# A change to a kernel

A Trainium2 kernel in raw Bass for eight cores. Each change is traced through the code before it is run; then its result is given, and at the end why.

## The inputs

From the reference program:

~~~python
kernel_name = 'mk_audio_tower_d4_tok_audfeat768_r4_a8b6ac'
~~~

The reference program's inputs, by name, type and shape, before any split over the cores:

~~~text
x: float32 [64, 64, 192]
L0_tok_w_down: float32 [192, 96]
L0_tok_b_down: float32 [96]
L0_tok_w_conv: float32 [96, 1, 4]
L0_tok_b_conv: float32 [96]
L0_tok_w_up: float32 [96, 192]
L0_tok_b_up: float32 [192]
L0_attn_in_proj_weight: float32 [576, 192]
L0_attn_in_proj_bias: float32 [576]
L0_attn_logit_scale: float32 [12, 1, 1]
L0_attn_head_scale: float32 [12, 1, 1]
L0_attn_out_w: float32 [192, 192]
L0_attn_out_b: float32 [192]
L0_ffn_gate_w: float32 [192, 8]
L0_ffn_gate_b: float32 [8]
L0_ffn_w1: float32 [8, 192, 768]
L0_ffn_b1: float32 [8, 768]
L0_ffn_w2: float32 [8, 768, 192]
L0_ffn_b2: float32 [8, 192]
L1_attn_qkv_w: float32 [576, 192]
L1_attn_qkv_b: float32 [576]
L1_attn_proj_w: float32 [192, 192]
L1_attn_proj_b: float32 [192]
L1_ffn_Wqk: float32 [192, 384]
L1_ffn_bqk: float32 [384]
L1_ffn_Wv: float32 [3, 192, 64]
L1_ffn_bv: float32 [3, 64]
L1_ffn_conv_w: float32 [64, 1, 3]
L1_ffn_conv_b: float32 [64]
L1_ffn_glob: float32 [4, 64]
L1_ffn_pos_bias: float32 [64, 64]
L1_ffn_Wg1: float32 [192, 32]
L1_ffn_bg1: float32 [32]
L1_ffn_Wg2: float32 [32, 3]
L1_ffn_bg2: float32 [3]
L1_ffn_Wp: float32 [192, 192]
L1_ffn_bp: float32 [192]
L2_attn_W_real: float32 [8, 192, 32]
L2_attn_W_imag: float32 [8, 192, 32]
L2_attn_pw1: float32 [8, 16, 192]
L2_attn_pb1: float32 [8, 16]
L2_attn_pw2: float32 [8, 16]
L2_attn_pb2: float32 [8]
L2_attn_m_real: float32 [8, 64, 32]
L2_attn_m_imag: float32 [8, 64, 32]
L2_attn_values: float32 [8, 64, 192]
L2_attn_gate_w: float32 [8, 1536]
L2_attn_gate_b: float32 [8]
L2_attn_out_w: float32 [192, 192]
L2_attn_out_b: float32 [192]
L2_attn_beta: float32 []
L2_attn_P_real: float32 [32, 32]
L2_attn_P_imag: float32 [32, 32]
L2_attn_C_real: float32 [32, 32]
L2_attn_C_imag: float32 [32, 32]
L2_attn_enc_r_w: float32 [32, 192]
L2_attn_enc_i_w: float32 [32, 192]
L2_attn_r_out_w: float32 [192, 64]
L2_attn_r_out_b: float32 [192]
L2_attn_ew1: float32 [3, 192, 192]
L2_attn_eb1: float32 [3, 192]
L2_attn_eg: float32 [3, 192]
L2_attn_ebt: float32 [3, 192]
L2_attn_ew2: float32 [3, 192, 192]
L2_attn_eb2: float32 [3, 192]
L2_attn_rw1: float32 [16, 192]
L2_attn_rb1: float32 [16]
L2_attn_rw2: float32 [3, 16]
L2_attn_rb2: float32 [3]
L2_ffn_router_w: float32 [8, 192]
L2_ffn_w1: float32 [8, 512, 192]
L2_ffn_w2: float32 [8, 192, 512]
L3_attn_w_qkv: float32 [576, 192]
L3_attn_w_proj: float32 [192, 192]
L3_attn_b_proj: float32 [192]
L3_ffn_router_w: float32 [5, 192]
L3_ffn_router_b: float32 [5]
L3_ffn_gate_w: float32 [5, 192, 256]
L3_ffn_up_w: float32 [5, 192, 256]
L3_ffn_down_w: float32 [5, 256, 192]
~~~

## The kernel

This version passes the check below. Parts that the changes do not touch are left out, as marked.

~~~python
from contextlib import ExitStack
import numpy as np
import concourse.bass as bass
from concourse import mybir
from concourse.alu_op_type import AluOpType as ALU
F32 = mybir.dt.float32
I32 = mybir.dt.int32
ACT = mybir.ActivationFunctionType
AX = mybir.AxisListType
P = 128
D = 192
C = 96
# ... lines 13 to 15 left out
T = TOK // P
# ... lines 17 to 19 left out
HEADS = 12
HP = 32
HW = HEADS * HP
# ... lines 23 to 32 left out
        self.sem = ctx.enter_context(nc.semaphore(name))
        self.primed, self.base = primed, 0
    def after(self, n):
        return self.base + self.primed + n
# ... lines 37 to 42 left out
        self.sem = ctx.enter_context(nc.semaphore(name))
# ... lines 44 to 52 left out
class Core:
# ... lines 54 to 57 left out
        self.T = T
# ... lines 59 to 64 left out
        self.ps = ctx.enter_context(nc.psum_tensor("psum", [P, 8, BANK], F32))
        self.dve = Chain(nc, ctx, "vector_step_done")
    def keep(self, name, shape):
        return self.ctx.enter_context(self.nc.sbuf_tensor(name, shape, F32))
    def buffer(self, mem, name, shape):
        self.buffers += 1
        return mem.enter_context(self.nc.sbuf_tensor(f"{name}_{self.buffers}", shape, F32))
# ... lines 72 to 99 left out
    nc, ps = k.nc, k.ps
# ... lines 101 to 156 left out
class Router:
    def __init__(self, k, L, E, kind, mem, lower=None, top=1, bank=0, own=None):
        self.own = own or k.T
        self.k, self.L, self.E, self.kind, self.lower, self.top, self.bank = k, L, E, kind, lower, top, bank
# ... lines 161 to 171 left out
    def vector(self, dve):
        k, L, E, kind, top = self.k, self.L, self.E, self.kind, self.top
# ... lines 174 to 176 left out
        pair = [P, own, E, E]
        link = lambda ins: k.dve(dve, ins)
# ... lines 179 to 193 left out
        L = L[:, 0:own, :]
# ... lines 195 to 236 left out
    nc, ps = k.nc, k.ps
# ... lines 238 to 342 left out
        sb = lambda name, shape: mem.enter_context(k.nc.sbuf_tensor(f"{tag}_{name}", shape, F32))
# ... lines 344 to 349 left out
        k.T = OWN
# ... lines 351 to 358 left out
        sb = lambda name, shape, kind=F32: mem.enter_context(k.nc.sbuf_tensor(f"f0_{name}", shape, kind))
        self.W, self.prior = sb("chosen", [P, T, FE]), sb("prior_tiles", [P, T + 1, FE])
        self.row, self.row_f, self.product = sb("row", [P, T], I32), sb("row_f", [P, T]), sb("row_product", [P, T, FE])
# ... lines 362 to 365 left out
        link = lambda ins: self.k.dve(dve, ins)
# ... lines 367 to 371 left out
def slot_experts(k, mem, plan, free, w1, w2):
    nc, ps, dram = k.nc, k.ps, k.dram
    sb = lambda name, shape: mem.enter_context(nc.sbuf_tensor(f"f0_{name}", shape, F32))
    RING, YRING = 2, 4
    NF = FF // P
    HALF = NF // 2
# ... lines 378 to 393 left out
    with nc.Block() as block:
# ... lines 395 to 452 left out
        def _(act):
# ... lines 454 to 459 left out
            for s in range(SLOTS):
# ... lines 461 to 464 left out
                for h in range(2):
                    act.wait_ge(hidden_in.sem, hidden_in.after(2 * s + h + 1))
                    cols = slice(h * HALF * P, (h + 1) * HALF * P)
# ... lines 468 to 514 left out
def diagonal_blocks(ps, bank, NJ, L, eng_copy, dst_of, blocks):
    for b in blocks:
        rows = slice(b * L, (b + 1) * L)
        src = ps[rows, bank:bank + NJ, 0:3 * P].rearrange("p j (g m) -> p j g m", m=P)[:, :, :, b * L:(b + 1) * L]
        last = eng_copy(dst_of(rows).rearrange("p (j g) m -> p j g m", j=NJ), src)
    return last
def in_turns(k, depth, step, link=None):
# ... lines 522 to 524 left out
        tiles = [newest - n for n in range(depth)]
# ... lines 526 to 530 left out
    def __init__(self, k, mem, tag, NJ, M, L, values, wo, bo, out_bank=0):
        self.k, self.NJ, self.M, self.L, self.values = k, NJ, M, L, values
        self.wo, self.bo, self.out_bank = wo, bo, out_bank
        sb = lambda name, shape: mem.enter_context(k.nc.sbuf_tensor(f"{tag}_{name}", shape, F32))
        S = self.S = NJ * self.G
        self.SC, self.PT, self.V = sb("scores", [P, 2, S, L]), sb("probs_t", [P, 2, S, P]), sb("values", [P, 2, S * M])
        self.OT, self.stat = sb("out_t", [NJ * M, 2, self.G, P]), sb("row_stat", [P, 2, S])
        self.exped, self.v_staged, self.out_ready = k.count("exped"), k.count("v_staged"), k.count("out_ready")
        self.probs_ready, self.pv_done = k.count("probs_ready", 2), k.count("pv_done", 2)
        self.ot_ready, self.out_added = k.count("ot_ready", 1), k.count("out_added", 1)
# ... lines 541 to 548 left out
        k, L, sc, st = self.k, self.L, self.SC[:, t % 2, :, :], self.stat[:, t % 2, :]
# ... lines 550 to 579 left out
        dst = k.ps[:, self.out_bank + 1, 0:D]
# ... lines 581 to 591 left out
def head_scores(pe, ps, q, kk):
    for g in range(3):
        for j in range(4):
            rows = slice(32 * j, 32 * j + 32)
            cols = slice(g * P, (g + 1) * P)
            last = pe.matmul(ps[:, 4 + j, cols], q[rows, cols], kk[rows, cols], start=True, stop=True)
    return last
def in_stages(k, *stages):
    last = max(lag for lag, _ in stages)
    for n in range(k.T + last):
        for lag, stage in stages:
            if 0 <= n - lag < k.T:
                stage(n - lag)
# ... lines 605 to 623 left out
def note_stats(k, dve, tiles, last=None):
# ... lines 625 to 627 left out
        last = dve.bn_stats(k.stats[:, t, :], k.H[:, t, :])
    k.dve(dve, last)
    for t in tiles:
        last = dve.bn_aggr(k.mv[:, t, :], k.stats[:, t, :])
# ... lines 632 to 654 left out
class InverseRoots:
# ... lines 656 to 658 left out
    def group(self, pool, g):
        k, four = self.k, slice(4 * g, 4 * g + 4)
        pool.wait_ge(self.stats_ready.sem, self.stats_ready.after(g + 1))
        pool.tensor_scalar(k.rstd[:, four], k.mv[:, four, 1], EPS, None, ALU.add).then_inc(self.var_ready.sem, 1)
        pool.wait_ge(self.var_ready.sem, self.var_ready.after(g + 1))
        pool.tensor_tensor(k.rstd[:, four], k.rstd[:, four], k.half[:, 0:4], ALU.pow).then_inc(self.ready.sem, 1)
# ... lines 665 to 677 left out
class CausalValues:
    def __init__(self, k, mem):
        self.k, self.w = k, k.w["f1"]
        sb = lambda name, shape: mem.enter_context(k.nc.sbuf_tensor(f"f1_{name}", shape, F32))
# ... lines 682 to 705 left out
    def values(self, pe, t):
# ... lines 707 to 719 left out
    def scores(self, dve, g):
        link = lambda ins: self.k.dve(dve, ins)
# ... lines 722 to 749 left out
class RoutedTiles:
# ... lines 751 to 753 left out
        sb = lambda name, shape: k.buffer(mem, f"place_{name}", shape)
        self.XR = sb("x_turned", [P, 2, NC, P])
        self.norm = ScaledNorm(k, "t", mem)
        self.best, self.equal, self.scores, self.sums = sb("best", [P, 4]), sb("equal", [P, 4, FE]), sb("scores", [P, 4, FE]), sb("router_sums", [P, FE])
# ... lines 758 to 794 left out
    def choose(self, dve, g):
        k, plan, w = self.k, self.plan, self.k.w["f0"]
        link = lambda ins: k.dve(dve, ins)
# ... lines 798 to 803 left out
        four, scores = slice(4 * g, 4 * g + 4), self.scores[:, :, :]
# ... lines 805 to 828 left out
        dst = k.ps[:, self.RANK_BANK, 4 * FE * g:4 * FE * (g + 1)]
        pe.matmul(dst, k.w["f0"]["before"][:, :], plan.W[:, four, :].rearrange("p t e -> p (t e)"), start=True, stop=False)
        last = pe.matmul(dst, k.ones[:, :], plan.prior[:, four, :].rearrange("p t e -> p (t e)"), start=False, stop=True)
# ... lines 832 to 836 left out
        link = lambda ins: k.dve(dve, ins)
# ... lines 838 to 854 left out
        link = lambda ins: k.dve(dve, ins)
# ... lines 856 to 873 left out
        for dst, of in ((slot_f, plan.shift[:, :]), (limit, counts)):
# ... lines 875 to 893 left out
        sb = lambda name, shape: mem.enter_context(k.nc.sbuf_tensor(f"{tag}_{name}", shape, F32))
        self.xt, self.W = sb("xt", [P, NC, OWN * P]), sb("weights", [P, T, E])
        self.XN, self.XR = sb("xn", [P, 2, D]), None
        self.roots = InverseRoots(k, tag)
# ... lines 898 to 947 left out
def route_tiles(k, tag, W, xt, alongside=()):
    nc, ps = k.nc, k.ps
    E = W.shape[2]
# ... lines 951 to 1005 left out
def rotary_attention(k, then):
    nc, ps = k.nc, k.ps
    w = k.w["a1"]
    B = P // 32
    with ExitStack() as mem:
        sb = lambda name, shape: mem.enter_context(nc.sbuf_tensor(f"a1_{name}", shape, F32))
        XN, XT = sb("xn", [P, 2, D]), sb("xt", [P, 2, NC, P])
        by_cos, by_sin = sb("by_cos", [P, 2, 2 * D]), sb("by_sin", [P, 2, 2 * D])
        QK, QKT = sb("qk", [P, 2 * HEADS, HP]), sb("qk_t", [P, 2, 2 * HEADS, HP])
        PB, PC = sb("probs_blocks", [P, 2, HEADS, P]), sb("probs_t", [P, 2, HEADS, 32])
        V, SC = sb("v", [P, 6, HEADS, HP]), sb("scores", [P, 3, HEADS, 32])
        top, total = sb("top", [P, HEADS]), sb("total", [P, 2, HEADS])
        OT = sb("o_t", [P, 2, 3, P])
# ... lines 1019 to 1023 left out
        qkv_in, v_ready, turned_in = k.count("a_qkv_in"), k.count("a_v_ready"), k.count("a_rotation_parts")
        rotated, qkt_ready = k.count("a_rotated"), k.count("a_qkt_ready")
        scores_in, shifted, exped = k.count("a_scores_in"), k.count("a_shifted"), k.count("a_exped")
        inverse_ready, divided = k.count("a_inverse_ready"), k.count("a_divided")
        probs_turned, probs_ready, pv_in = k.count("a_probs_turned"), k.count("a_probs_ready"), k.count("a_pv_in")
        ot_ready, out_in, added = k.count("a_ot_ready"), k.count("a_out_in"), k.count("a_added")
        heads = lambda x: x.rearrange("p (h d) -> p h d", d=16)
        with nc.Block() as block:
# ... lines 1032 to 1071 left out
            def _(pe):
# ... lines 1073 to 1079 left out
                def qkv(t):
# ... lines 1081 to 1088 left out
                def scores(t):
# ... lines 1090 to 1098 left out
                def values(t):
# ... lines 1100 to 1121 left out
            def _(act):
                def values(t):
# ... lines 1124 to 1126 left out
                    act.copy(V[:, t % 6, :, 0:16], heads(ps[:, 2, 0:D])).then_inc(v_ready.sem, 1)
                def exps(t):
                    act.wait_ge(shifted.sem, shifted.after(t + 1))
                    act.activation(SC[:, t % 3, :, :], SC[:, t % 3, :, :], ACT.Exp, scale=0.25).then_inc(exped.sem, 1)
# ... lines 1131 to 1135 left out
                def spread_out(t):
# ... lines 1137 to 1139 left out
                    act.copy(OT[:, t % 2, :, :], ps[:, 4, 0:3 * P]).then_inc(ot_ready.sem, 1)
                act.wait_ge(zeros_ready.sem, zeros_ready.after(1))
                act.wait_ge(fixed_ready.sem, fixed_ready.after(1))
                def place(t):
                    act.wait_ge(probs_turned.sem, probs_turned.after(t + 1))
# ... lines 1145 to 1149 left out
                    last.then_inc(probs_ready.sem, 1)
# ... lines 1151 to 1153 left out
            def _(dve):
# ... lines 1155 to 1163 left out
                def sums(t):
                    dve.wait_ge(exped.sem, exped.after(t + 1))
# ... lines 1166 to 1168 left out
                    dve.reciprocal(total[:, t % 2, :], total[:, t % 2, :]).then_inc(inverse_ready.sem, 1)
                def turn_probs(t):
                    dve.wait_ge(divided.sem, divided.after(t + 1))
                    if t >= 2:
                        dve.wait_ge(probs_ready.sem, probs_ready.after(t - 1))
                    dve.transpose(PC[:, t % 2, :, :].rearrange("p h n -> p (h n)"), SC[:, t % 3, :, :].rearrange("p h n -> p (h n)")).then_inc(probs_turned.sem, 1)
                def shift(t):
                    dve.wait_ge(scores_in.sem, scores_in.after(t + 1))
                    if t >= 3:
                        dve.wait_ge(probs_turned.sem, probs_turned.after(t - 2))
                    s = ps[:, 3, 0:HEADS * 32].rearrange("p (h m) -> p h m", m=32)
                    k.dve(dve, dve.tensor_reduce(top[:, :], s, AX.X, ALU.max))
                    dve.tensor_tensor(SC[:, t % 3, :, :], s, top[:, :].unsqueeze(2).broadcast_to([P, HEADS, 32]), ALU.subtract).then_inc(shifted.sem, 1)
# ... lines 1182 to 1223 left out
class MemoryFold:
    def __init__(self, k, mem):
        self.k = k
        sb = lambda name, shape: mem.enter_context(k.nc.sbuf_tensor(f"a2_{name}", shape, F32))
# ... lines 1228 to 1259 left out
        k, ps, w = self.k, self.k.ps, self.k.w["a2"]
# ... lines 1261 to 1270 left out
        for bank, name in zip(self.SLOTS_BANKS, ("m1", "m2")):
# ... lines 1272 to 1274 left out
    def keep(self, act):
        ps = self.k.ps
# ... lines 1277 to 1284 left out
        for n, bank in enumerate(self.SLOTS_BANKS):
            for j in range(2):
                rows = slice(64 * j, 64 * j + 64)
                src = ps[rows, bank, :].rearrange("p (g s) -> p g s", g=4)[:, :, rows]
# ... lines 1289 to 1295 left out
def causal_mixture(k, first, fold, roots):
    nc, ps = k.nc, k.ps
    w = k.w["f1"]
    E, HD, B = 3, 64, P // 32
    with ExitStack() as mem:
        sb = lambda name, shape: mem.enter_context(nc.sbuf_tensor(f"f1_{name}", shape, F32))
        xt, VG, W = first.xt, first.VG, first.W
        QK, QC = sb("qk", [P, 3, 4, P]), sb("q_conv", [HD, 2, P])
        SC, PC, PT = sb("scores", [P, 4, E, 32]), sb("probs_t", [P, 2, E, 32]), sb("probs_blocks", [P, 2, E, P])
        top, total, OT = sb("top", [P, E]), sb("total", [P, 2, E]), sb("o_t", [P, 2, 2, P])
# ... lines 1306 to 1309 left out
        scores_in, masked, shifted, exped = k.count("c_scores_in"), k.count("c_masked"), k.count("c_shifted"), k.count("c_exped")
        share_ready, divided, probs_turned, probs_ready = (k.count(f"c_{n}") for n in ("share_ready", "divided", "probs_turned", "probs_ready"))
        pv_in, ot_ready, out_in, added = k.count("c_pv_in"), k.count("c_ot_ready"), k.count("c_out_in"), k.count("c_added")
# ... lines 1313 to 1315 left out
        with nc.Block() as block:
            @block.gpsimd
            def _(pool):
                fold.normalise(pool)
                def divide(t):
                    pool.wait_ge(share_ready.sem, share_ready.after(t + 1))
                    s = SC[:, t % 4, :, :]
                    pool.tensor_tensor(s, s, wide(total[:, t % 2, :]), ALU.mult).then_inc(divided.sem, 1)
                in_stages(k, (0, divide), (4, by_fours(lambda g: roots.group(pool, g) if g < 3 else None)))
            @block.tensor
            def _(pe):
# ... lines 1327 to 1334 left out
                def scores(t):
# ... lines 1336 to 1348 left out
                def values(t):
                    pe.wait_ge(probs_ready.sem, probs_ready.after(t + 1))
                    if t >= 1:
                        pe.wait_ge(ot_ready.sem, ot_ready.after(t))
# ... lines 1353 to 1357 left out
                def project(t):
                    pe.wait_ge(ot_ready.sem, ot_ready.after(t + 1))
# ... lines 1360 to 1367 left out
            def _(act):
                def keep_qk(t):
# ... lines 1370 to 1375 left out
                def exps(t):
                    act.wait_ge(shifted.sem, shifted.after(t + 1))
                    act.activation(SC[:, t % 4, :, :], SC[:, t % 4, :, :], ACT.Exp).then_inc(exped.sem, 1)
                def spread_out(t):
# ... lines 1380 to 1383 left out
                    act.copy(OT[0:HD, t % 2, 1, :], ps[0:HD, pv_bank, P:2 * P]).then_inc(ot_ready.sem, 1)
                def place(t):
                    act.wait_ge(probs_turned.sem, probs_turned.after(t + 1))
# ... lines 1387 to 1391 left out
                    last.then_inc(probs_ready.sem, 1)
# ... lines 1393 to 1397 left out
            def _(dve):
                link = lambda ins: k.dve(dve, ins)
                def convolve(t):
# ... lines 1401 to 1403 left out
                    q, src = QC[:, t % 2, :], QK[0:HD, t % 3, 0, :]
# ... lines 1405 to 1409 left out
                def shift(t):
                    dve.wait_ge(scores_in.sem, scores_in.after(t + 1))
                    if t >= 4:
                        dve.wait_ge(probs_turned.sem, probs_turned.after(t - 3))
# ... lines 1414 to 1417 left out
                    dve.tensor_tensor(sc, sc, wide(top[:, :]), ALU.subtract).then_inc(shifted.sem, 1)
                def shares(t):
                    s = total[:, t % 2, :]
                    dve.wait_ge(exped.sem, exped.after(t + 1))
                    if t >= 2:
                        dve.wait_ge(divided.sem, divided.after(t - 1))
                    link(dve.tensor_reduce(s, SC[:, t % 4, :, :], AX.X, ALU.add))
                    link(dve.reciprocal(s, s))
                    dve.tensor_tensor(s, s, W[:, t, :], ALU.mult).then_inc(share_ready.sem, 1)
                def turn_probs(t):
                    dve.wait_ge(divided.sem, divided.after(t + 1))
                    if t >= 2:
                        dve.wait_ge(probs_ready.sem, probs_ready.after(t - 1))
                    dve.transpose(PC[:, t % 2, :, :].rearrange("p e n -> p (e n)"), SC[:, t % 4, :, :].rearrange("p e n -> p (e n)")).then_inc(probs_turned.sem, 1)
                def add(t):
# ... lines 1433 to 1437 left out
                    if t % 4 == 3:
                        last.then_inc(roots.stats_ready.sem, 1)
                k.dve.start()
                dve.memset(OT[HD:HD + 1, :, 1, :], 1.0)
                dve.memset(PT[:, :, :, :], 0.0).then_inc(fixed_ready.sem, 1)
# ... lines 1443 to 1449 left out
                in_stages(k, (2, shift), (1, convolve), (2, lambda t: choose() if t == 0 else None), (3, shares), (4, turn_probs), (6, add))
# ... lines 1451 to 1454 left out
        for s in (qk_in, qk_ready, conv_ready, scores_in, masked, shifted, exped,
                  share_ready, divided, probs_turned, probs_ready, pv_in, ot_ready, out_in, added):
            s.passed(T)
SINKHORN = 10
def transport_attention(k):
    nc = k.nc
    with ExitStack() as mem:
        sb = lambda name, shape: mem.enter_context(nc.sbuf_tensor(f"a3_{name}", shape, F32))
        wq, wv, wo, bo = (k.w["a3"][n] for n in ("wq", "wv", "wo", "bo"))
        eye, off = sb("eye", [P, 32]), sb("off", [P, 32])
        V, K = sb("v", [P, k.T, HW]), sb("kernel", [P, k.T, HEADS, 32])
# ... lines 1466 to 1469 left out
        Z = sb("z", [P, k.T, HEADS, 32])
# ... lines 1471 to 1473 left out
        with nc.Block() as block:
# ... lines 1475 to 1492 left out
            def _(act):
                def step(new, old):
                    if new is not None:
                        act.wait_ge(a.probs_ready.sem, a.probs_ready.room(new + 1))
                        act.activation(a.SC[:, new % 2, :, :], Z[:, new, :, :], ACT.Exp, scale=0.25).then_inc(a.exped.sem, 1)
# ... lines 1498 to 1505 left out
def transport_kernel(k, mem, Q, K, off):
    nc, ps = k.nc, k.ps
    norm = mem.enter_context(nc.sbuf_tensor("a3_norm", [P, k.T, HEADS], F32))
    QN = mem.enter_context(nc.sbuf_tensor("a3_qn", [P, 2, HW], F32))
    QT = mem.enter_context(nc.sbuf_tensor("a3_qt", [P, 2, HW], F32))
# ... lines 1511 to 1516 left out
    qt_ready = k.count("qt_ready", 2)
# ... lines 1518 to 1520 left out
    with nc.Block() as block:
        @block.scalar
        def _(act):
# ... lines 1524 to 1526 left out
            def step(new, old):
# ... lines 1528 to 1531 left out
                if new is not None:
                    act.wait_ge(qn_turned.sem, qn_turned.after(new + 1))
                    act.copy(QT[:, new % 2, :], ps[:, new % 2, 0:HW]).then_inc(qt_ready.sem, 1)
            in_turns(k, 2, step)
            act.wait_ge(scores_out.sem, scores_out.after(2 * k.T))
            for n in range(k.T):
                part = K[:, n, :, :]
                act.activation(part, part, ACT.Exp, bias=ten[:, :], scale=10.0).then_inc(kernel_ready.sem, 1)
        @block.vector
        def _(dve):
# ... lines 1542 to 1549 left out
            def step(new, old):
                if new is not None:
# ... lines 1552 to 1554 left out
                    dve.tensor_tensor(as3(QN[:, p, :]), as3(Q[:, new, :]),
                                      norm[:, new, :].unsqueeze(2).broadcast_to([P, HEADS, HP]),
# ... lines 1557 to 1562 left out
            for n in range(k.T):
                dve.wait_ge(kernel_ready.sem, kernel_ready.after(n + 1))
                part = K[:, n, :, :]
                dve.tensor_tensor(part, part, off[:, :].unsqueeze(1).broadcast_to([P, HEADS, 32]), ALU.mult)
        @block.tensor
        def _(pe):
            def step(new, old):
                if old is not None:
                    pe.wait_ge(qt_ready.sem, qt_ready.after(old + 1))
                    pe.wait_ge(scores_out.sem, scores_out.room(2 * old + 2))
                    head_scores(pe, ps, QT[:, old % 2, :], QT[:, old % 2, :]).then_inc(scores_in.sem, 1)
                if new is not None:
                    p = new % 2
                    pe.wait_ge(qn_ready.sem, qn_ready.after(new + 1))
                    pe.wait_ge(qt_ready.sem, qt_ready.room(new + 1))
# ... lines 1578 to 1584 left out
    for s in (qn_ready, qn_turned, qt_ready, scores_in):
        s.passed(k.T)
    scores_out.passed(2 * k.T)
def scale_kernel(k, mem, K, Z, eye):
    nc, ps = k.nc, k.ps
    pairs = k.T * HEADS
    full = [P, pairs, 32]
    one = [P, HEADS, 32]
# ... lines 1593 to 1596 left out
    top, top_t = (mem.enter_context(nc.sbuf_tensor(f"a3_{n}", [P, n_top], F32)) for n in ("top", "top_t"))
# ... lines 1598 to 1603 left out
    own = slice(HEADS, 2 * HEADS)
    with nc.Block() as block:
        @block.tensor
        def _(pe):
            for n in range(STEPS):
                src, _ = ends(n)
                pe.wait_ge(scaled.sem, scaled.after(n + 1))
                for h in range(HEADS):
                    for b in range(P // 32):
                        rows = slice(32 * b, 32 * b + 32)
                        last = pe.matmul(ps[rows, 0, h:h + 1], K[rows, 0, h, :], src[rows, h:h + 1], start=True, stop=True)
                last.then_inc(sums_in.sem, 1)
        @block.vector
        def _(dve):
# ... lines 1618 to 1621 left out
            def first_tile(n):
                _, dst = ends(n)
                dve.wait_ge(sums_in.sem, sums_in.after(n + 1))
                dve.reciprocal(dst[:, 0:HEADS], ps[:, 0, 0:HEADS]).then_inc(scaled.sem, 1)
            def second_tile(n):
                src, dst = ends(n)
                along_rows(spread[:, own, :], src[:, own])
# ... lines 1629 to 1659 left out
        def _(pool):
            pool.wait_ge(u_ready.sem, u_ready.after(1))
            pool.tensor_tensor(KU[:, :, :], rows3(K), u[:, :].unsqueeze(2).broadcast_to(full), ALU.mult).then_inc(ku_ready.sem, 1)
    for c in (u_ready, ku_ready):
        c.passed(1)
    sums_in.passed(STEPS)
    scaled.passed(STEPS + 1)
# ... lines 1667 to 1680 stand in the diff
        length2_ready, root_ready, length_ready = k.count("s_length2_ready"), k.count("s_root_ready"), k.count("s_length_ready")
        qn_ready, qn_turned, qt_ready = k.count("s_qn_ready"), k.count("s_qn_turned"), k.count("s_qt_ready")
        scores_in, shifted, probs_turned = k.count("s_scores_in"), k.count("s_shifted"), k.count("s_probs_turned")
        exped, inverse_ready, divided, probs_ready = k.count("s_exped"), k.count("s_inverse_ready"), k.count("s_divided"), k.count("s_probs_ready")
        pv_in, ot_ready = k.count("s_pv_in"), k.count("s_ot_ready")
        heads = lambda x: x.rearrange("p (h d) -> p h d", d=16)
        wide = lambda x: x.unsqueeze(2).broadcast_to([P, HEADS, L])
        group = lambda fn: lambda t: fn(t // 4) if t % 4 == 3 else None
        with nc.Block() as block:
            @block.gpsimd
            def _(pool):
# ... lines 1692 to 1694 left out
                pool.memset(V[0:L, :, :, 0, 16:17], 1.0).then_inc(zeros_ready.sem, 1)
                pool.wait_ge(zeros_ready.sem, zeros_ready.after(2))
                def normalise(t):
                    pool.wait_ge(length_ready.sem, length_ready.after(t // 4 + 1))
                    if t >= 2:
                        pool.wait_ge(qn_turned.sem, qn_turned.after(t - 1))
                    by = length[:, t, :].unsqueeze(2).broadcast_to([P, 2 * HEADS, 16])
# ... lines 1702 to 1708 stand in the diff
            def _(pe):
# ... lines 1710 to 1717 stand in the diff
                    if t >= 1:
                        pe.wait_ge(raw_ready.sem, raw_ready.after(t))
                    for c in range(NC):
                        last = pe.matmul(ps[:, 0, 0:2 * D], xt[:, c, t * P:(t + 1) * P], w["w"][:, c, 0:2 * D], start=(c == 0), stop=(c == NC - 1))
                    last.then_inc(qk_in.sem, 1)
                def turn_qn(t):
# ... lines 1724 to 1731 stand in the diff
                            last = pe.transpose(ps[:, 2 + m, g * P:(g + 1) * P], src, k.ident[:, :])
# ... lines 1733 to 1760 stand in the diff
                        for b in range(P // L):
                            for j in range(4):
                                h, rows = 4 * g + j, slice(L * (j % 2), L * (j % 2) + L)
                                last = pe.matmul(ps[32 * j:32 * j + 32, 1, g * P + b * L:g * P + b * L + L], V[rows, t % VT, b, h // 2, :],
# ... lines 1765 to 1776 stand in the diff
                        act.wait_ge(pv_in.sem, pv_in.after(t - 1))
                    act.copy(PT[:, t % 2, :, :].rearrange("p (m g) n -> p m (g n)", m=2), ps[:, 2:4, 0:3 * P]).then_inc(probs_ready.sem, 1)
                def spread_q(t):
                    act.wait_ge(qn_turned.sem, qn_turned.after(t + 1))
                    if t >= 2:
                        act.wait_ge(scores_in.sem, scores_in.after(t - 1))
                    act.copy(QT[:, t % 2, :, :], ps[:, 2:4, 0:HW]).then_inc(qt_ready.sem, 1)
                def keep_qk(t):
                    act.wait_ge(qk_in.sem, qk_in.after(t + 1))
                    if t >= RAW:
                        act.wait_ge(qn_ready.sem, qn_ready.after(t - RAW + 1))
                    if t >= 2:
                        act.wait_ge(length2_ready.sem, length2_ready.after(t - 1))
                    act.copy(RW[:, t % RAW, :, :], heads(ps[:, 0, 0:2 * D]))
                    act.activation(SQ[:, t % 2, :, :], heads(ps[:, 0, 0:2 * D]), ACT.Square).then_inc(raw_ready.sem, 1)
                def roots(g):
# ... lines 1793 to 1795 left out
                def spread_out(t):
                    act.wait_ge(pv_in.sem, pv_in.after(t + 1))
                    n = P // L
                    for g in range(3):
                        dst = OT[:, g, :].rearrange("p (l n) -> p n l", l=L)[:, n * t:n * t + n, :]
                        last = act.copy(dst, ps[:, 1, g * P:(g + 1) * P].rearrange("p (n l) -> p n l", l=L))
                    last.then_inc(ot_ready.sem, 1)
# ... lines 1803 to 1809 stand in the diff
                def keep_v(t):
                    dve.wait_ge(v_in.sem, v_in.after(t + 1))
                    if t >= VT:
                        dve.wait_ge(pv_in.sem, pv_in.after(t - VT + 1))
                    for half in range(2):
                        for b in range(2):
                            src = ps[b * L:(b + 1) * L, 1, 0:D].rearrange("p (h two d) -> p h two d", two=2, d=16)[:, :, half, :]
                            last = dve.tensor_copy(V[half * L:(half + 1) * L, t % VT, b, :, 0:16], src)
                    last.then_inc(v_ready.sem, 1)
                def sums(t):
# ... lines 1820 to 1835 stand in the diff
                    dve.tensor_reduce(length[:, t, :], SQ[:, t % 2, :, :], AX.X, ALU.add).then_inc(length2_ready.sem, 1)
                def inverse_lengths(g):
                    x = length[:, 4 * g:4 * g + 4, :]
                    dve.wait_ge(root_ready.sem, root_ready.after(g + 1))
                    link(dve.tensor_scalar(x, x, 1e-12, None, ALU.max))
                    link(dve.reciprocal(x, x))
                    q = x[:, :, 0:HEADS]
                    dve.tensor_tensor(q, q, w["log_scale"][:, :].unsqueeze(1).broadcast_to([P, 4, HEADS]), ALU.mult).then_inc(length_ready.sem, 1)
# ... lines 1844 to 1852 left out
                in_stages(k, (8, sums), (2, group(inverse_lengths)), (7, shift), (0, keep_v), (1, lengths))
# ... lines 1854 to 1868 left out
        for s in (v_in, qk_in, v_ready, raw_ready, length2_ready, qn_ready, qn_turned, qt_ready, scores_in, shifted, probs_turned,
                  exped, inverse_ready, divided, probs_ready, pv_in, ot_ready):
# ... lines 1871 to 1874 left out
    with nc.Block() as block:
        @block.tensor
        def _(pe):
# ... lines 1878 to 1884 left out
            in_stages(k, (0, project), (2, lambda t: then.turn(pe, t, added)), (3, lambda t: then.score(pe, t)),
                      (7, by_fours(lambda g: then.rank(pe, g))))
        @block.scalar
        def _(act):
            in_stages(k, (2, lambda t: then.spread(act, t)), (1, by_fours(lambda g: then.norm.root(act, g))), (6, lambda t: then.normalise(act, t)))
        @block.vector
        def _(dve):
# ... lines 1892 to 1901 left out
            in_stages(k, (0, add), (2, by_fours(lambda g: then.norm.invert(dve, g))), (4, by_fours(lambda g: then.choose(dve, g))),
# ... lines 1903 to 1910 left out
        def _(sp):
            each = FE // W2_PARTS
            for n in range(W2_PARTS):
                sp.wait_ge(added.sem, added.after(2 * n + 1))
                part = slice(n * each, (n + 1) * each)
# ... lines 1916 to 1920 left out
def temporal_tokens(k, xt):
    nc, ps = k.nc, k.ps
    FR, B, N = 16, 4, 64
    SPAN = FR * B * N
    H, L = FR // 2, 64
    FRAMES = P * L // TOK
    with ExitStack() as mem:
        sb = lambda name, shape: mem.enter_context(nc.sbuf_tensor(f"tok_{name}", shape, F32))
# ... lines 1929 to 1944 left out
        with nc.Block() as block:
# ... lines 1946 to 1968 left out
            def _(pool):
# ... lines 1970 to 1980 left out
                in_stages(k, (0, normalise))
            @block.tensor
            def _(pe):
# ... lines 1984 to 2013 left out
                in_stages(k, (0, turn), (1, up), (7, turn_x))
            @block.scalar
            def _(act):
# ... lines 2017 to 2036 left out
                in_stages(k, (0, spread_z), (2, by_fours(lambda g: norm.root(act, g))), (7, spread_x))
            @block.vector
            def _(dve):
# ... lines 2040 to 2068 left out
                in_stages(k, (0, add), (1, by_fours(lambda g: norm.invert(dve, g))))
# ... lines 2070 to 2082 left out
QH, QS, QD = 8, 64, 32
# ... lines 2084 to 2087 left out
        sb = lambda name, shape: mem.enter_context(nc.sbuf_tensor(f"a2_{name}", shape, F32))
# ... lines 2089 to 2099 left out
class Templates:
    def __init__(self, k, mem):
        self.k = k
        sb = lambda name, shape: mem.enter_context(k.nc.sbuf_tensor(f"a2_{name}", shape, F32))
# ... lines 2104 to 2107 left out
        self.negated, self.exped = k.landing("beta_negated"), k.landing("beta_exped")
# ... lines 2109 to 2111 left out
    def exp(self, act):
        beta = self.k.w["a2"]["beta"]
        act.wait_ge(self.negated.sem, self.negated.after(1))
        act.activation(beta[:, :], beta[:, :], ACT.Exp).then_inc(self.exped.sem, 1)
    def share(self, dve):
        link, beta = (lambda ins: self.k.dve(dve, ins)), self.k.w["a2"]["beta"]
        dve.wait_ge(self.exped.sem, self.exped.after(1))
# ... lines 2119 to 2121 left out
    def square(self, dve):
        PC = self.k.w["a2"]["pc"]
# ... lines 2124 to 2132 left out
        link, PC, prod, g_ = (lambda ins: self.k.dve(dve, ins)), self.k.w["a2"]["pc"], self.prod, self.g
        dve.wait_ge(self.inverted.sem, self.inverted.after(2))
        both = PC[:, :, :].rearrange("p (x a) d -> p x (a d)", x=2)
# ... lines 2136 to 2144 left out
        link, PC, prod, A4 = (lambda ins: self.k.dve(dve, ins)), self.k.w["a2"]["pc"], self.prod, self.A4
        Pr, Pi, Cr, Ci = (PC[:, n, :] for n in range(4))
        g_re, g_im = self.g[:, 0:1], self.g[:, 1:2]
        X, Y = A4[:, 0, 0, :], A4[:, 0, 1, :]
# ... lines 2149 to 2170 left out
def memory_read(k, mem, H1, p_tok, fold, roots, rotations):
    nc, ps = k.nc, k.ps
    w = k.w["a2"]
    sb = lambda name, shape: mem.enter_context(nc.sbuf_tensor(f"a2_{name}", shape, F32))
# ... lines 2175 to 2179 left out
    inverse_rest, lengths, scores = sb("inverse_rest", [P, T, QH]), sb("lengths", [P, 2, 32]), sb("gate_scores", [P, 2, 32])
# ... lines 2181 to 2189 left out
    gt, lowest, total = sb("gates", [P, 2, QH]), sb("gate_lowest", [P, 2]), sb("gate_total", [P, 4])
# ... lines 2191 to 2200 left out
    with nc.Block() as block:
# ... lines 2202 to 2293 left out
        def _(act):
# ... lines 2295 to 2324 left out
            def exps(t):
# ... lines 2326 to 2329 left out
                act.activation(gt[:, m, :], gt[:, m, :], ACT.Exp, bias=lowest[:, m:m + 1], scale=-1.0,
                               accum_out=total[:, t % 4:t % 4 + 1]).then_inc(gates_exped.sem, 1)
            in_stages(k, (0, parts), (3, spread_attn), (1, square), (3, exps), (3, lambda t: rotations.exp(act) if t == 0 else None), (4, spread_gated))
        @block.vector
        def _(dve):
            link = lambda ins: k.dve(dve, ins)
            k.arrived(dve, "a2")
            for t in range(T):
                dve.wait_ge(roots.ready.sem, roots.ready.after(t // 4 + 1))
# ... lines 2339 to 2379 left out
            def shift(t):
# ... lines 2381 to 2383 left out
                dve.transpose(scores[:, m, :], ps[:, 5, 0:32]).then_inc(scores_turned.sem, 1)
# ... lines 2385 to 2410 left out
def reasoning(k, mem, H1, H2, p_tok, rotations):
    nc, ps = k.nc, k.ps
    w = k.w["a2"]
    sb = lambda name, shape: mem.enter_context(nc.sbuf_tensor(f"a2_{name}", shape, F32))
    NT, GROUPS, K = 4, T // 4, 64
    beta, ENC, AB, QE = w["beta"], w["wenc"], rotations.AB, rotations.QE
    HT, ER, SQ = sb("h1_t", [P, 2, NC, P]), sb("enc_products", [P, T, 3 * K]), sb("enc_squares", [P, T, K])
    CP, QC = sb("coupling", [P, T, 32]), sb("coupling_q", [P, T, 32])
    top, total, change, scale = (sb(n, [P, T]) for n in ("coupling_top", "coupling_total", "p_change", "enc_scale"))
# ... lines 2420 to 2424 left out
    shifted, exped, multiplied = k.count("r_shifted"), k.count("r_exped"), k.count("r_multiplied")
    feats_ready, feats_turned, ft_ready = k.count("r_feats_ready"), k.count("r_feats_turned"), k.count("r_ft_ready")
    reason_in, h2_ready = k.count("r_reason_in"), k.count("r_h2_ready")
    group = lambda fn: lambda t: fn(t // NT) if t % NT == NT - 1 else None
    pair = lambda fn: lambda t: fn(t // 2) if t % 2 else None
    of = lambda g: slice(NT * g, NT * g + NT)
# ... lines 2431 to 2433 left out
    with nc.Block() as block:
# ... lines 2435 to 2482 left out
        def _(act):
# ... lines 2484 to 2491 left out
            def exps(g):
# ... lines 2493 to 2564 left out
def routed_experts(k, mem, H2, ahead):
    nc, ps = k.nc, k.ps
    w = k.w["a2"]
    sb = lambda name, shape: mem.enter_context(nc.sbuf_tensor(f"a2_{name}", shape, F32))
    W1, NR, HALF = KE * D, 16, T // 2
    cut = 2 * D
    HT, X, RI = sb("h2_t", [P, 2, NC, P]), sb("x", [P, T, W1]), sb("router_in", [P, T, NR])
# ... lines 2572 to 2584 left out
    with nc.Block() as block:
# ... lines 2586 to 2628 left out
        def _(act):
# ... lines 2630 to 2643 left out
            def exps(n):
# ... lines 2645 to 2674 left out
        def _(dve):
# ... lines 2676 to 2684 left out
            def scores(n):
# ... lines 2686 to 2767 left out
def build(nc, dram, out):
    with ExitStack() as ctx:
# ... lines 2770 to 2788 left out
        with ExitStack() as mem:
            k.weights(mem, "a2", ("wpz", "wri", "pw2", "pb2", "m1", "m2", "vt", "wout", "wgate", "ob", "gb", "pick",
                                  "pc", "beta", "wenc", "wet", "wr", "blocks", "eye", "w1", "eg", "ebt", "w2", "b2", "rw2", "rb2"))
            fold, roots = MemoryFold(k, mem), InverseRoots(k, "m")
            with ExitStack() as both:
                values = CausalValues(k, both)
# ... lines 2795 to 2825 left out
def expert_rows(w):
    E, F, _ = w.shape
# ... lines 2828 to 2836 left out
def layouts(i):
# ... lines 2838 to 2866 left out
    cols = np.concatenate([head(0), head(2), D + head(0), D + head(2), head(1), D + head(1)])
# ... lines 2868 to 2881 left out
    order = np.arange(8).reshape(4, 2).T.reshape(8)
# ... lines 2883 to 2948 left out
    for core in range(CORES):
# ... lines 2950 to 2955 left out
~~~

## The check

Each version is built for the chip and then run in the instruction-level simulator with its race detector on. The run must end, and the outputs must be finite and agree with the reference within bounds. A version can fail by a data race, a semaphore race, a deadlock, NaN or inf, wrong values, a read of memory that it has not written, or a refusal by the build. The simulator fills memory that was never written with NaN and refuses most reads of bytes that still belong to an earlier tile. The race detector takes semaphore waits and drains, with what follows from them, as order. Queue order serves between TensorE's matmuls and transposes, except in the row-tile case below; on another engine it does not order a compute instruction's write after an earlier compute instruction's read, whatever the distance. It also counts as data races, when nothing orders them, two engines on one PSUM bank and 32-partition quadrant, reads included; two matmuls from different row tiles of one tiling mode into one bank and quadrant; and two Pool instructions in which different Q7 cores both read or both write the same 16 partitions, the cores being counted from each operand's start partition. A wait on an engine's compute instruction covers its earlier compute instructions. Most reads of SBUF or PSUM bytes last written under another tensor's name are refused, padding included.

## Change 1, to the kernel above

~~~diff
--- before.py
+++ after.py
@@ -1667,14 +1667,14 @@
 def cosine_attention(k, outer, xt, XF, plan):
     nc, ps = k.nc, k.ps
     w = k.w["a0"]
-    L, VT, RAW = 64, 12, 8
+    L, VT, RAW, SR = 64, 12, 8, 4
     OT = outer.enter_context(nc.sbuf_tensor("a0_o_t", [P, 3, TOK], F32))
     with ExitStack() as mem:
         sb = lambda name, shape: mem.enter_context(nc.sbuf_tensor(f"a0_{name}", shape, F32))
         V, RW = sb("v", [P, VT, 2, HEADS // 2, HP]), sb("raw", [P, RAW, 2 * HEADS, 16])
         SQ, length = sb("squares", [P, 2, 2 * HEADS, 16]), sb("length", [P, T, 2 * HEADS])
         QN, QT = sb("qn", [P, 2, 2 * HEADS, HP]), sb("q_t", [P, 2, 2, HW])
-        SC, PT = sb("scores", [P, 3, HEADS, L]), sb("probs_t", [P, 2, HEADS // 2, P])
+        SC, PT = sb("scores", [P, SR, HEADS, L]), sb("probs_t", [P, 2, HEADS // 2, P])
         top, total = sb("top", [P, HEADS]), sb("total", [P, 2, HEADS])
         limit_ready, scale_ready, zeros_ready, fixed_ready = k.count("s_limit_ready"), k.count("s_scale_ready"), k.count("s_zeros_ready"), k.count("s_fixed_ready")
         v_in, qk_in, v_ready, raw_ready = k.count("s_v_in"), k.count("s_qk_in"), k.count("s_v_ready"), k.count("s_raw_ready")
@@ -1702,7 +1702,7 @@
                     pool.tensor_tensor(QN[:, t % 2, :, 0:16], RW[:, t % RAW, :, :], by, ALU.mult).then_inc(qn_ready.sem, 1)
                 def divide(t):
                     pool.wait_ge(inverse_ready.sem, inverse_ready.after(t + 1))
-                    s = SC[:, t % 3, :, :]
+                    s = SC[:, t % SR, :, :]
                     pool.tensor_tensor(s, s, wide(total[:, t % 2, :]), ALU.mult).then_inc(divided.sem, 1)
                 in_stages(k, (8, divide), (5, normalise))
             @block.tensor
@@ -1710,8 +1710,8 @@
                 def qkv(t):
                     if t >= 1:
                         pe.wait_ge(v_ready.sem, v_ready.after(t))
-                    if t >= 10:
-                        pe.wait_ge(ot_ready.sem, ot_ready.after(t - 9))
+                    if t >= 11:
+                        pe.wait_ge(ot_ready.sem, ot_ready.after(t - 10))
                     for c in range(NC):
                         last = pe.matmul(ps[:, 1, 0:D], xt[:, c, t * P:(t + 1) * P], w["w"][:, c, 2 * D:3 * D], start=(c == 0), stop=(c == NC - 1))
                     last.then_inc(v_in.sem, 1)
@@ -1724,8 +1724,8 @@
                     pe.wait_ge(qn_ready.sem, qn_ready.after(t + 1))
                     if t >= 1:
                         pe.wait_ge(qt_ready.sem, qt_ready.after(t))
-                    if t >= 3:
-                        pe.wait_ge(probs_ready.sem, probs_ready.after(t - 2))
+                    if t >= 4:
+                        pe.wait_ge(probs_ready.sem, probs_ready.after(t - 3))
                     for m in range(2):
                         for g in range(3):
                             src = QN[:, t % 2, HEADS * m + 4 * g:HEADS * m + 4 * g + 4, :].rearrange("p h d -> p (h d)")
@@ -1733,28 +1733,29 @@
                     last.then_inc(qn_turned.sem, 1)
                 def scores(t):
                     pe.wait_ge(qt_ready.sem, qt_ready.after(t + 1))
-                    if t >= 1:
-                        pe.wait_ge(shifted.sem, shifted.after(t))
-                    for g in range(3):
-                        for b in range(P // L):
-                            for j in range(4):
+                    if t >= 2:
+                        pe.wait_ge(shifted.sem, shifted.after(t - 1))
+                    for order in (((0, 0), (1, 1), (2, 0), (3, 1)), ((1, 0), (0, 1), (3, 0), (2, 1))):
+                        for g in range(3):
+                            for j, b in order:
                                 rows, cols = slice(32 * j, 32 * j + 32), slice(g * P + b * L, g * P + b * L + L)
-                                last = pe.matmul(ps[b * L:(b + 1) * L, 4 + j, g * L:(g + 1) * L], QT[rows, t % 2, 0, cols], QT[rows, t % 2, 1, cols],
+                                out = slice(256 * (j % 2) + g * L, 256 * (j % 2) + (g + 1) * L)
+                                last = pe.matmul(ps[b * L:(b + 1) * L, 4 + 2 * (t % 2) + j // 2, out], QT[rows, t % 2, 0, cols], QT[rows, t % 2, 1, cols],
                                                  start=True, stop=True)
                     last.then_inc(scores_in.sem, 1)
                 def turn_probs(t):
                     pe.wait_ge(divided.sem, divided.after(t + 1))
-                    pe.wait_ge(qt_ready.sem, qt_ready.after(min(t + 3, T)))
+                    pe.wait_ge(qt_ready.sem, qt_ready.after(min(t + 4, T)))
                     if t >= 1:
                         pe.wait_ge(probs_ready.sem, probs_ready.after(t))
                     for m in range(2):
                         for g in range(3):
-                            src = SC[:, t % 3, 6 * m + 2 * g:6 * m + 2 * g + 2, :].rearrange("p h n -> p (h n)")
+                            src = SC[:, t % SR, 6 * m + 2 * g:6 * m + 2 * g + 2, :].rearrange("p h n -> p (h n)")
                             last = pe.transpose(ps[:, 2 + m, g * P:(g + 1) * P], src, k.ident[:, :])
                     last.then_inc(probs_turned.sem, 1)
                 def values(t):
                     pe.wait_ge(probs_ready.sem, probs_ready.after(t + 1))
-                    pe.wait_ge(v_ready.sem, v_ready.after(min(t + 10, T)))
+                    pe.wait_ge(v_ready.sem, v_ready.after(min(t + 11, T)))
                     if t >= 1:
                         pe.wait_ge(ot_ready.sem, ot_ready.after(t))
                     for g in range(3):
@@ -1765,12 +1766,12 @@
                                                  PT[rows, t % 2, h // 2, b * L:(b + 1) * L], start=True, stop=True)
                     last.then_inc(pv_in.sem, 1)
                 k.arrived(pe, "a0")
-                in_stages(k, (7, scores), (6, turn_qn), (0, qkv), (8, turn_probs), (9, values))
+                in_stages(k, (7, scores), (6, turn_qn), (0, qkv), (9, turn_probs), (10, values))
             @block.scalar
             def _(act):
                 def exps(t):
                     act.wait_ge(shifted.sem, shifted.after(t + 1))
-                    act.activation(SC[:, t % 3, :, :], SC[:, t % 3, :, :], ACT.Exp).then_inc(exped.sem, 1)
+                    act.activation(SC[:, t % SR, :, :], SC[:, t % SR, :, :], ACT.Exp).then_inc(exped.sem, 1)
                 def keep_probs(t):
                     act.wait_ge(probs_turned.sem, probs_turned.after(t + 1))
                     if t >= 2:
@@ -1803,7 +1804,7 @@
                 k.arrived(act, "a0")
                 act.wait_ge(limit_ready.sem, limit_ready.after(1))
                 act.activation(w["log_scale"][:, :], w["log_scale"][:, :], ACT.Exp).then_inc(scale_ready.sem, 1)
-                in_stages(k, (10, spread_out), (6, spread_q), (7, exps), (0, keep_qk), (8, keep_probs), (1, group(roots)))
+                in_stages(k, (11, spread_out), (6, spread_q), (7, exps), (0, keep_qk), (9, keep_probs), (1, group(roots)))
             @block.vector
             def _(dve):
                 link = lambda ins: k.dve(dve, ins)
@@ -1820,16 +1821,17 @@
                     dve.wait_ge(exped.sem, exped.after(t + 1))
                     if t >= 2:
                         dve.wait_ge(divided.sem, divided.after(t - 1))
-                    link(dve.tensor_reduce(total[:, t % 2, :], SC[:, t % 3, :, :], AX.X, ALU.add))
+                    link(dve.tensor_reduce(total[:, t % 2, :], SC[:, t % SR, :, :], AX.X, ALU.add))
                     dve.reciprocal(total[:, t % 2, :], total[:, t % 2, :]).then_inc(inverse_ready.sem, 1)
                 def shift(t):
                     dve.wait_ge(scores_in.sem, scores_in.after(t + 1))
-                    if t >= 3:
-                        dve.wait_ge(probs_turned.sem, probs_turned.after(t - 2))
-                    s = ps[:, 4:8, 0:3 * L].rearrange("p j (g n) -> p j g n", n=L)
+                    if t >= SR:
+                        dve.wait_ge(probs_turned.sem, probs_turned.after(t - SR + 1))
+                    pair = ps[:, 4 + 2 * (t % 2):6 + 2 * (t % 2), :].rearrange("p k (i c) -> p (k i) c", i=2)
+                    s = pair[:, :, 0:3 * L].rearrange("p j (g n) -> p j g n", n=L)
                     by_bank = top[:, :].rearrange("p (g j) -> p j g", j=4)
                     link(dve.tensor_reduce(by_bank, s, AX.X, ALU.max))
-                    dst = SC[:, t % 3, :, :].rearrange("p (g j) n -> p j g n", j=4)
+                    dst = SC[:, t % SR, :, :].rearrange("p (g j) n -> p j g n", j=4)
                     dve.tensor_tensor(dst, s, by_bank.unsqueeze(3).broadcast_to([P, 4, 3, L]), ALU.subtract).then_inc(shifted.sem, 1)
                 def lengths(t):
                     dve.wait_ge(raw_ready.sem, raw_ready.after(t + 1))
~~~

### Trace

1. The hunks in order.
 - `L, VT, RAW, SR = 64, 12, 8, 4` and `SC` as `[P, SR, HEADS, L]`: the SBUF score ring goes from 3 to 4 slots, adding 12·64·4 = 3072 bytes per partition.
 - `divide`, `exps`, `sums`, `turn_probs`, `shift`: the `SC` index becomes `t % SR`.
 - `qkv`: the `ot_ready` wait moves from t - 9 at t >= 10 to t - 10 at t >= 11 (bank 1).
 - `turn_qn`: the `probs_ready` wait moves from t - 2 to t - 3 (banks 2, 3).
 - `scores`: the `shifted` wait moves from t to t - 1; outputs go to banks `4 + 2 * (t % 2) + j // 2`, columns `256 * (j % 2) + g * L`; the loop order becomes two passes over (j, b).
 - `turn_probs`: the `qt_ready` bound becomes t + 4. `values`: the `v_ready` bound becomes t + 11.
 - PE lags: `turn_probs` 8→9, `values` 9→10. ACT lags: `spread_out` 10→11, `keep_probs` 8→9.
 - `shift`: the ring wait becomes t - SR + 1, and the PSUM view covers two banks in halves.

2. `SC` ring. Does `shift(4)` overwrite slot 0 too early? It waits `probs_turned.after(4 - 4 + 1)` = 1, the PE's last read of tile 0 in slot 0. That read itself follows `divided`, which follows `inverse_ready`, which follows `exped`. For t=9 the wait is 6, so tile 5, also slot 1, has been read. All five users index by `t % SR`. This closes.

3. Bank 1, shared by `qkv`, `values` and their evacuations. PE trip n runs `scores(n-7)`, `turn_qn(n-6)`, `qkv(n)`, `turn_probs(n-9)`, `values(n-10)`. At n=11, `qkv(11)` waits `ot_ready.after(1)`, the evacuation of `values(0)` issued in trip 10. `values(0)` in trip 10 waits `v_ready.after(11)`, so tile 10, just produced by `qkv(10)`, has been copied out. In the tail `min(t + 11, T)` stays at T. The V ring: `keep_v(12)` waits `pv_in.after(1)`, and `values(0)` was issued in trip 10. Bank 1 closes.

4. Banks 2 and 3. At n=10, `turn_qn(4)` waits `probs_ready.after(1)`, the evacuation of `turn_probs(0)` from trip 9. In trip 9 `turn_probs(0)` waits `qt_ready.after(4)`, the copy of tile 3 that `turn_qn(3)` wrote earlier in the same trip. Each use therefore follows the preceding evacuation. These banks close.

5. Can the new lags form a cycle? ACT trip n starts with `spread_out(n-11)`, fed by PE trip n-1, then `spread_q(n-6)`, fed by `turn_qn` early in PE trip n. Then `exps(n-7)` needs DVE `shift(n-7)`, which needs `scores(n-7)`, first in PE trip n. `shift` sits behind `sums(n-8)`, whose `exped` comes from ACT trip n-1 and whose `divided` count n-9 (tile n-10) comes from Pool trip n-2. `keep_qk(n)` waits on PE's QK work of trip n, before `turn_probs`. PE's `turn_probs(n-9)` needs `spread_q(n-6)` and Pool's `divide(n-9)`, already a trip back. `keep_probs(n-9)` follows it, and `values(n-10)` needs `keep_probs(n-10)` from ACT trip n-1. Every wait points to an earlier trip or an earlier place in the trip, so no deadlock.

6. Bank alternation between tiles. `scores(0)` writes banks 4 and 5, `scores(1)` banks 6 and 7 without a wait, `scores(2)` waits `shifted.after(1)`, after the last DVE read of banks 4 and 5. For t=7 the wait is 6, so tile 5 (banks 6 and 7) has been read. DVE reads one pair while PE writes the other. Cross-tile use closes.

7. The view in `shift`. `pair` flattens (k, i) with steps of 512 and 256 elements, assuming a 512-element bank (the line for `BANK` is left out; the Trainium skill gives 2 KiB banks). Index j = 2k + i, and the writer uses bank j // 2, half j % 2, the same mapping. Columns reach 256 + 192 = 448, within the bank. `dst` and `by_bank` keep h = 4g + j. The values and written ranges agree.

8. Matmuls inside one `scores(t)`. `rows = slice(32 * j, 32 * j + 32)` puts each j on its own 32-row tile; the output rows `b * L:(b + 1) * L` make a 64-column tile, two quadrants. Take t=0. Which row tiles write bank 4, quadrants 0 and 1? In the first pass j=0, b=0, for g = 0, 1, 2. In the second pass `((1, 0), (0, 1), (3, 0), (2, 1))` puts j=1, b=0 there. So row tiles 0 and 1 both write bank 4 × quadrants 0-1, at columns 0..191 and 256..447. The removed code gave each j its own bank, `4 + j`.

9. Does anything order those two? The first-pass sequence ends (0,0), (1,1), (2,0), (3,1) at g=2, and the second pass begins at once with (1,0) at g=0. No wait stands between the passes; the one increment is on the final matmul. Disjoint columns do not help: the Trainium skill's PSUM page says two row tiles may not access one bank at the same time, that software must synchronise them, and that a collision goes by bank and quadrant, not address.

10. Does the pass order suffice? Neighbours within a pass never share a bank and quadrant: (0,0) and (1,1) lie in different quadrants, (2,0) and (3,1) in bank 5. At the boundary only three matmuls separate (0,0) from (1,0). The tile (row 1, columns 0-63) has not been used in the first pass, so array occupancy does not hold it back. The tensor-engine page does say matmuls start and end in program order, with different tiles starting about 4 ns apart and overlapping. Four starts make about 16 ns, less than the 27 ns that 64 columns take even warm, so in-order ends do not keep the writes apart. The check likewise takes queue order between TensorE's matmuls and transposes except across row tiles of one tiling mode that write one bank and quadrant.

11. Do other pairs repeat this? Row tile 0 against 1 also meet in bank 4 × quadrants 2-3, and 2 against 3 in both halves of bank 5, four conflicts per tile. `values` differs: its row tile is fixed by `j % 2` for output quadrant j, so no quadrant sees two row tiles there. `start=True` in the second pass clears has-written bits for the bank and quadrants, but no output accumulates, so data is unharmed by that.

12. Weighing: the rings, lags and views in steps 2-7 hold. The second pass of the first `scores(0)` writes bank 4 from row tile 1 with no semaphore after row tile 0's write into the same quadrants. This is in the issued program on every schedule and is met at the first tile. The remaining doubt is whether the two-pass spacing counts as separation; nothing printed supplies such order. The forecast is a data race on a PSUM bank.

Verdict before the run: it fails with a data race (chance of passing: 17 in 100).

### Result

The version failed with a data race.

~~~text
PsumBankConflict: PSUM bank conflict (core 0): PE WRITE(psum) and the earlier PE WRITE(psum) both use PSUM bank 4, partitions 0-31, and nothing orders them: the earlier instruction is PE instruction #123 and engine PE is only synchronized with PE instructions through #110. PSUM collision: two Tensor Engine matmuls from different row tiles (stationary operands at SBUF partitions 0 and 32, tiling mode 32x64) write the same PSUM bank quadrant (partitions 0-63 and 0-63) without ordering. The PE array runs different row tiles of one tiling mode concurrently; on trn2 this is NRT error 1004 (PSUM_COLLISION) at 4 or more fp32 columns per matmul and silently wrong sums at 1-2 columns.
Prior Instruction I-762 :  PE Matmult out=[dt.float32@psum_set+2176:[[4096, 64], [1, 64]]] in=[dt.float32@a0_q_t_set+640:[[1536, 32], [1, 64]], dt.float32@a0_q_t_set+256:[[1536, 32], [1, 64]]] start_tensor_calc=True stop_tensor_calc=True tile_size=(32, 64) tile_position=(0, 0) 
Current Instruction I-766 :  PE Matmult out=[dt.float32@psum_set+2304:[[4096, 64], [1, 64]]] in=[dt.float32@a0_q_t_set+49536:[[1536, 32], [1, 64]], dt.float32@a0_q_t_set+49152:[[1536, 32], [1, 64]]] start_tensor_calc=True stop_tensor_calc=True tile_size=(32, 64) tile_position=(32, 0) 
~~~

## Trying a fix

Steps 8 to 10 found it: I-762 (row tile 0, first pass) and I-766 (row tile 32, second pass) meet in bank 4, partitions 0-63, with PE synchronized only through #110. Two banks per tile must be shared, so a completion wait or an explicit drain has to separate the passes; `scores_in` can count each.

~~~diff
--- before.py
+++ after.py
@@ -1736,5 +1736,7 @@
                     if t >= 2:
                         pe.wait_ge(shifted.sem, shifted.after(t - 1))
-                    for order in (((0, 0), (1, 1), (2, 0), (3, 1)), ((1, 0), (0, 1), (3, 0), (2, 1))):
+                    for turn, order in enumerate((((0, 0), (1, 1), (2, 0), (3, 1)), ((1, 0), (0, 1), (3, 0), (2, 1)))):
+                        if turn == 1:
+                            pe.wait_ge(scores_in.sem, scores_in.after(2 * t + 1))
                         for g in range(3):
                             for j, b in order:
@@ -1743,5 +1745,5 @@
                                 last = pe.matmul(ps[b * L:(b + 1) * L, 4 + 2 * (t % 2) + j // 2, out], QT[rows, t % 2, 0, cols], QT[rows, t % 2, 1, cols],
                                                  start=True, stop=True)
-                    last.then_inc(scores_in.sem, 1)
+                        last.then_inc(scores_in.sem, 1)
                 def turn_probs(t):
                     pe.wait_ge(divided.sem, divided.after(t + 1))
@@ -1781,5 +1783,5 @@
                     act.wait_ge(qn_turned.sem, qn_turned.after(t + 1))
                     if t >= 2:
-                        act.wait_ge(scores_in.sem, scores_in.after(t - 1))
+                        act.wait_ge(scores_in.sem, scores_in.after(2 * t - 2))
                     act.copy(QT[:, t % 2, :, :], ps[:, 2:4, 0:HW]).then_inc(qt_ready.sem, 1)
                 def keep_qk(t):
@@ -1825,5 +1827,5 @@
                     dve.reciprocal(total[:, t % 2, :], total[:, t % 2, :]).then_inc(inverse_ready.sem, 1)
                 def shift(t):
-                    dve.wait_ge(scores_in.sem, scores_in.after(t + 1))
+                    dve.wait_ge(scores_in.sem, scores_in.after(2 * t + 2))
                     if t >= SR:
                         dve.wait_ge(probs_turned.sem, probs_turned.after(t - SR + 1))
@@ -1869,5 +1871,6 @@
         for s in (root_ready, length_ready):
             s.passed(T // 4)
-        for s in (v_in, qk_in, v_ready, raw_ready, length2_ready, qn_ready, qn_turned, qt_ready, scores_in, shifted, probs_turned,
+        scores_in.passed(2 * T)
+        for s in (v_in, qk_in, v_ready, raw_ready, length2_ready, qn_ready, qn_turned, qt_ready, shifted, probs_turned,
                   exped, inverse_ready, divided, probs_ready, pv_in, ot_ready):
             s.passed(T)
~~~

The wait for 2t + 1 covers all twelve matmul groups of the first pass, so the second pass starts behind them; within either pass each bank and quadrant has one row tile. Both readers, `shift` and `spread_q`, now count two per tile. No semaphore is added. The main risk is a use of `scores_in` or an unusual `passed` rule in left-out lines, besides a fault hidden by the first; both seem less likely than success. Chance of passing: 87 in 100.

The patched version passed the check.

The pass confirms that the wait for `2 * t + 1` supplies the missing order, and that the doubled counts fit the lines left out, on which `passed(2 * T)` rested. The patch cures the fault and keeps the two-bank alternation and the 4-slot ring. It gives up the overlap between the two passes of one tile. The patched version was not run on a chip. No other printed place needs mending.

## Why change 1 failed

The deciding rule is in the message and the Trainium skill's PSUM page: queue order does not serve between different row tiles of one tiling mode that write one bank and quadrant, and disjoint columns still collide. Before the change `4 + j` gave every row tile its own bank, so no order was needed.

A chip can be harmed: for such writes the message gives NRT error 1004 at 4 or more columns per matmul, and these have 64.

The trace in hindsight. Steps 8 and 9 decided it, and they hold: two row tiles in bank 4 × quadrants 0-1, with no wait between the passes. Step 10 placed the reported pair, and 762 to 766 agrees. Its 16 ns against 27 ns is an estimate from quoted rates, not run for this layout.

Step 7 rested on the left-out `BANK` line; 512 elements fit the printed offsets, since 2176 and 2304 both fall in bank 4. The result settles the doubt in step 12: pass spacing is not taken as order. The patched version keeps the rings, the lags, the bank alternation and the view in `shift`, and it passed the check, which agrees with steps 2 to 7. The other three of the four conflicts in step 11 were not reported, as the run stopped at the first; the one wait between the passes covers them too.

To carry over. When a change packs matmul outputs from several row tiles of one tiling mode into fewer PSUM banks, list the row tile for each bank and quadrant; writes from two row tiles there need a wait or a drain between them, since disjoint columns and spacing by a few matmuls give no order.
